# A change to a kernel

A Trainium2 kernel in raw Bass. Each change is traced through the code before it is run; then its result is given, and at the end why.

## The inputs

The reference program's inputs, by name, type and shape:

~~~text
x: float32 [2, 256, 128]
ctx_1024: float32 [2, 512, 128]
mask_1x1xSxS2_ik1: int32 [1, 1, 256, 512]
L0_attn_Wq: float32 [128, 1024]
L0_attn_bq: float32 [1024]
L0_attn_Wk: float32 [128, 1024]
L0_attn_bk: float32 [1024]
L0_attn_Wv: float32 [128, 1024]
L0_attn_bv: float32 [1024]
L0_attn_Wo: float32 [1024, 128]
L0_attn_bo: float32 [128]
L0_xattn_Wq: float32 [128, 128]
L0_xattn_bq: float32 [128]
L0_xattn_Wk: float32 [128, 128]
L0_xattn_bk: float32 [128]
L0_xattn_Wv: float32 [128, 128]
L0_xattn_bv: float32 [128]
L0_xattn_Wo: float32 [128, 128]
L0_xattn_bo: float32 [128]
L0_ffn_gate_w: float32 [128, 8]
L0_ffn_w_gate: float32 [8, 128, 256]
L0_ffn_w_up: float32 [8, 128, 256]
L0_ffn_w_down: float32 [8, 256, 128]
L0_ffn_ws_gate: float32 [128, 256]
L0_ffn_ws_up: float32 [128, 256]
L0_ffn_ws_down: float32 [256, 128]
~~~

## The kernel

This version passes the check below. Parts that the changes do not touch are left out, as marked.

~~~python
from contextlib import ExitStack
import concourse.bass as bass
from concourse import mybir
F32 = mybir.dt.float32
BF16 = mybir.dt.bfloat16
ALU = mybir.AluOpType
ACT = mybir.ActivationFunctionType
AX = mybir.AxisListType
P = 128
B, S, D = 2, 256, 128
C = S // P
NC_ = B * C
T = B * S
H1, HD1 = 16, 64
NP = H1 // 2
H2, HD2 = 16, 8
SK = 512
KC = SK // P
TK = B * SK
PARTS = 3
KSTACK = PARTS * PARTS * HD2
HG = 4
NG = H2 // HG
CW = P // HG
NE, FF = 8, 256
# ... lines 26 to 28 left out
BANK = 512
SCALE1 = 1.0 / 8.0
SCALE2 = float(HD2) ** -0.5
PT_SLOTS = 6
PT_BANK, O_BANK, MID_BANK = 4, 6, 7
N_SELF = B * NP
# ... lines 35 to 54 stand in the diff
def index_of(kind, which):
    return [x[:2] for x in ITEMS].index((kind, which))
def build(nc, a, out):
    with ExitStack() as ctx:
        def sb(name, shape, dt=F32):
            return ctx.enter_context(nc.sbuf_tensor(name, shape, dt))
        def sem(name):
            return ctx.enter_context(nc.semaphore(name))
        ps = ctx.enter_context(nc.psum_tensor("ps", [P, 8, BANK], F32))
        ident = sb("ident", [P, P])
        x_in = sb("x_in", [P, NC_, D])
        x_bo = sb("x_bo", [P, NC_, D])
        x1 = sb("x1", [P, NC_, D])
        x1_bo = x_bo
        x2 = x_in
        bo1 = sb("bo1", [P, D])
        bo2 = sb("bo2", [P, D])
        stats = sb("stats", [P, NC_, 6])
        mean_var = sb("mean_var", [P, NC_, 2])
        var_eps = sb("var_eps", [P, NC_])
        minus_half = sb("minus_half", [P, NC_])
        rstd = sb("rstd", [P, NC_])
        x_hat = sb("x_hat", [P, NC_, D])
        x_hat_t = sb("x_hat_t", [P, T])
        w_in1 = sb("w_in1", [P, 3, H1 * HD1])
        wq1, wk1, wv1 = (w_in1[:, i, :] for i in range(3))
        wo1 = sb("wo1", [P, NP, D])
        biases = sb("biases", [P, 3 * NP + 2])
        bias1 = biases[:, 0:3 * NP].rearrange("p (i n) -> p i n", i=3)
        bias2 = biases[:, 3 * NP:3 * NP + 2]
        bq1_s = sb("bq1_s", [P, NP])
        q1_t = sb("q1_t", [P, NP, T])
        k1_t = sb("k1_t", [P, NP, T])
        v1 = sb("v1", [P, NC_, H1 * HD1])
        o1_t = sb("o1_t", [P, NP, T])
# ... lines 90 to 96 left out
        k2_parts = prob1_flat[:, 0:PARTS * TK // 2].bitcast(BF16).rearrange("p (j t) -> p j t", j=PARTS)
        mask_in = prob1_t_flat[:, 0:C * SK].bitcast(mybir.dt.int32).rearrange("p (c k) -> p c k", c=C)
        ctx_in = prob1_t_flat[:, C * SK:C * SK + B * KC * D].rearrange("p (c d) -> p c d", d=D)
        context = sb("context", [P, 3, TK])
        ctx_t, k2_t, k2_rest = (context[:, i, :] for i in range(3))
        wq2 = sb("wq2", [P, D])
        wk2 = sb("wk2", [P, D])
        wv2 = sb("wv2", [P, D])
        wo2 = sb("wo2", [P, NG, D])
# ... lines 106 to 109 left out
        q2_parts = sb("q2_parts", [P, PARTS, S], BF16)
        k2_stack = sb("k2_stack", [KSTACK, H2, TK], BF16)
        q2_stack = sb("q2_stack", [KSTACK, H2, T], BF16)
        v2 = sb("v2", [P, B * KC, H2, CW])
# ... lines 114 to 121 left out
        prob2 = [attn_tile(*x).rearrange("p (c k) -> p c k", c=C) for x in ((q1_t, 2), (q1_t, 3), (k1_t, 0))]
        prob2_t = [attn_tile(k1_t, 1)]
# ... lines 124 to 126 left out
        o2_t = k1_t[:, 4:8, :]
# ... lines 128 to 130 left out
        wd = v1[:, :, :].rearrange("p c n -> p (c n)")[:, 0:(NE + 1) * FC * D]\
# ... lines 132 to 134 left out
        y_part = [k1_t[:, 2 + i, 0:C * D].rearrange("p (c n) -> p c n", c=C) for i in (0, 1)]
        acc = k1_t[:, 0, :].rearrange("p (c n) -> p c n", c=NC_)
        y_out = k1_t[:, 1, :].rearrange("p (c n) -> p c n", c=NC_)
        rank = sb("rank", [P, NC_, NE])
        logit = sb("logit", [P, NC_, NE])
        gate_e = sb("gate_e", [P, NC_, NE])
        gate_s = sb("gate_s", [P, NC_, NE])
        pick = sb("pick", [P, NC_, NE])
        pick1 = sb("pick1", [P, NC_, NE])
        pick2 = sb("pick2", [P, NC_, NE])
        rest = sb("rest", [P, NC_, NE])
        w_e = sb("w_e", [P, NC_, NE])
        col = sb("col", [P, 6, NC_])
        k2_dram = nc.dram_tensor("k2_dram", [PARTS, D, TK], BF16, kind="Internal").ap()
        q2_dram = nc.dram_tensor("q2_dram", [B, PARTS, D, S], BF16, kind="Internal").ap()
        d_x, d_ctx, d_wk2, d_wv2, d_wq2 = map(sem, ("d_x", "d_ctx", "d_wk2", "d_wv2", "d_wq2"))
        d_wq1, d_wk1, d_wv1, d_wo1 = map(sem, ("d_wq1", "d_wk1", "d_wv1", "d_wo1"))
        d_bias, d_mask, d_bo, d_pad, d_ffn, d_wd = map(sem, ("d_bias", "d_mask", "d_bo", "d_pad", "d_ffn", "d_wd"))
        d_kdram, d_kstack, d_out = map(sem, ("d_kdram", "d_kstack", "d_out"))
        d_qdram = [sem(f"d_qdram{b}") for b in range(B)]
# ... lines 155 to 160 stand in the diff
        s_var, s_rstd, s_xhat, s_xhat_ps, s_xhat_t = map(sem, ("s_var", "s_rstd", "s_xhat", "s_xhat_ps", "s_xhat_t"))
        s_kparts, s_qparts, s_maskadd = map(sem, ("s_kparts", "s_qparts", "s_maskadd"))
        s_xbo, s_x1, s_x1bo, s_x2 = map(sem, ("s_xbo", "s_x1", "s_x1bo", "s_x2"))
        s_score1, s_low1, s_exp1, s_rec1, s_norm1 = map(sem, ("s_score1", "s_low1", "s_exp1", "s_rec1", "s_norm1"))
        s_turn1, s_pt1, s_pv1, s_o1 = map(sem, ("s_turn1", "s_pt1", "s_pv1", "s_o1"))
        s_wo, s_q2ps = map(sem, ("s_wo", "s_q2ps"))
        s_wide2 = sem("s_wide2")
        s_score2, s_low2, s_exp2, s_rec2 = map(sem, ("s_score2", "s_low2", "s_exp2", "s_rec2"))
        s_turn2a, s_turn2b, s_pt2a, s_pt2b = map(sem, ("s_turn2a", "s_turn2b", "s_pt2a", "s_pt2b"))
        s_orec_ps, s_orec, s_o2 = map(sem, ("s_orec_ps", "s_orec", "s_o2"))
        s_logit, s_lshift, s_gexp, s_we = map(sem, ("s_logit", "s_lshift", "s_gexp", "s_we"))
        s_g, s_u, s_silu, s_hid, s_y, s_ypart, s_acc = map(sem, (
# ... lines 173 to 177 left out
        def _(sp):
            def load(dst, src, s):
                sp.dma_start(dst, src).then_inc(s, 16)
            load(x_in[:, :, :], chunks(a["x"]), d_x)
            load(ctx_in, chunks(a["ctx_1024"]), d_ctx)
            load(wk2[:, :], a["L0_xattn_Wk"], d_wk2)
            load(wq1, a["L0_attn_Wq"], d_wq1)
            load(wk1, a["L0_attn_Wk"], d_wk1)
            load(wv2[:, :], a["L0_xattn_Wv"], d_wv2)
            load(wv1, a["L0_attn_Wv"], d_wv1)
            load(mask_in, a["mask_1x1xSxS2_ik1"].rearrange("a b (c p) k -> p (a b c) k", p=P), d_mask)
            load(wq2[:, :], a["L0_xattn_Wq"], d_wq2)
            load(wo1[:, :, :], a["L0_attn_Wo"].rearrange("(p r) n -> r p n", r=P), d_wo1)
# ... lines 191 to 201 stand in the diff
            load(wu[:, NE, :], a["L0_ffn_ws_up"], d_ffn)
            load(gate_w[:, :], a["L0_ffn_gate_w"], d_ffn)
            for b in range(B):
# ... lines 205 to 215 stand in the diff
                    load(wd[:, NE, :, :], a["L0_ffn_ws_down"].rearrange("(f r) n -> r f n", r=P), d_wd)
            out_c = chunks(out)
            for b in range(B):
                sp.wait_ge(s_ypart, (b + 1) * (NE + 1))
                load(out_c[:, b * C:(b + 1) * C, :], y_out[:, b * C:(b + 1) * C, :], d_out)
            sp.wait_ge(d_out, 16 * B)
        @block.gpsimd
        def _(pool):
            chain = [0]
            def link(ins):
                chain[0] += 1
                ins.then_inc(s_pool, 1)
# ... lines 228 to 232 left out
            def reciprocal_std(k, first, count):
                pool.wait_ge(s_var, k + 1)
                link(nc.gpsimd.tensor_scalar(var_eps[:, first:first + count], mean_var[:, first:first + count, 1],
                                             EPS, None, ALU.add))
                nc.gpsimd.tensor_tensor(rstd[:, first:first + count], var_eps[:, first:first + count],
                                        minus_half[:, first:first + count], ALU.pow).then_inc(s_rstd, 1)
            reciprocal_std(0, 0, NC_)
            nc.gpsimd.memset(wo2[:, :, :], 0.0).then_inc(s_pad0, 1)
# ... lines 241 to 244 left out
            pool.dma_start(bo1[:, :], a["L0_attn_bo"].rearrange("(o n) -> o n", o=1).to_broadcast([P, D])).then_inc(d_bo, 16)
            pool.dma_start(bo2[:, :], a["L0_xattn_bo"].rearrange("(o n) -> o n", o=1).to_broadcast([P, D])).then_inc(d_bo, 16)
            pool.wait_ge(s_pad0, 2)
            for g in range(HG):
                rows = slice(CW * g, CW * g + HD2)
                pool.dma_start(wo2[rows, :, :], a["L0_xattn_Wo"].rearrange("(k g d) n -> g d k n", g=HG, d=HD2)[g]
# ... lines 251 to 255 left out
            for c in range(NC_):
                nc.gpsimd.tensor_tensor(x_bo[:, c, :], x_in[:, c, :], bo1[:, :], ALU.add).then_inc(s_xbo, 1)
            def add_bo2(b):
                pool.wait_ge(s_x1, b + 1)
                for c in range(b * C, (b + 1) * C):
                    nc.gpsimd.tensor_tensor(x1_bo[:, c, :], x1[:, c, :], bo2[:, :], ALU.add).then_inc(s_x1bo, 1)
# ... lines 262 to 274 left out
            def divide2(k):
# ... lines 276 to 278 left out
                link(nc.gpsimd.tensor_tensor(o, o_rec[:, 0, :], o_rec[:, 1, :], ALU.mult))
                nc.gpsimd.tensor_scalar(o, o, bv2[:, hg:hg + 1], None, ALU.add).then_inc(s_o2, 1)
            pool.wait_ge(d_pad, 32 * HG)
            for g in range(LAST_G + 2):
                n = g - N_SELF
                if n >= HG and n % HG == 0 and n <= N_CROSS:
# ... lines 285 to 296 stand in the diff
            for i in range(N_FFN):
                b, k = divmod(i, NE + 1)
                if 1 <= k < NE:
                    pool.wait_ge(s_ypart, i + 1)
                    if k > 1:
                        pool.wait_ge(s_acc, b * (NE - 1) + k - 1)
                    sums = acc[:, b * C:(b + 1) * C, :]
                    nc.gpsimd.tensor_tensor(sums, sums, y_part[k % 2], ALU.add).then_inc(s_acc, 1)
        @block.scalar
        def _(act):
            act.dma_start(biases[:, :], a["biases"]).then_inc(d_bias, 16)
            act.wait_ge(d_bias, 16)
            nc.scalar.mul(bq1_s[:, :], bias1[:, 0, :], -SCALE1).then_inc(s_bq, 1)
            def evacuate(j, kind, which):
                act.wait_ge(s_item, j + 1)
                bank = ps[:, j % 8, :]
                if kind == "ctx_t":
                    ins = nc.scalar.copy(ctx_t[:, which * BANK:(which + 1) * BANK], bank)
                elif kind == "kx":
                    ins = nc.scalar.activation(k2_t[:, which * BANK:(which + 1) * BANK], bank, ACT.Identity,
                                               bias=bias2[:, 1:2])
                elif kind == "vx":
                    if which == 0:
                        act.wait_ge(s_const, 1 + NE)
                    ins = nc.scalar.copy(v2[:, which * KC:(which + 1) * KC, :, 0:HD2],
                                         bank.rearrange("p (c h d) -> p c h d", c=KC, h=H2))
                elif kind == "x_t":
                    ins = nc.scalar.copy(x_hat_t[:, :], bank)
                elif kind == "q":
                    if which == 0:
# ... lines 327 to 335 stand in the diff
                    evacuate(j, kind, which)
            def x_hat_evac(k, b):
                act.wait_ge(s_xhat_ps, k)
                nc.scalar.copy(x_hat_t[:, b * S:(b + 1) * S], ps[:, MID_BANK, 0:S]).then_inc(s_xhat_t, 1)
# ... lines 340 to 350 stand in the diff
            def exp1(s):
                for r in range(2):
                    act.wait_ge(s_low1, 2 * s + r + 1)
                    if s >= 2:
                        act.wait_ge(s_rec1, 2 * (s - 2) + r + 1)
                    if s >= 3:
                        act.wait_ge(s_turn1, 2 * (s - 3) + r + 1)
                    for c in range(C):
                        e = nc.scalar.activation(prob1[:, s % 3, r, c * S:(c + 1) * S],
                                                 ps[:, 2 * (s % 2) + r, c * S:(c + 1) * S], ACT.Exp,
# ... lines 361 to 363 left out
            def exp2(n):
                for c in range(C):
# ... lines 366 to 368 left out
                    if n % HG == 0 and c == 0 and n >= 2 * HG:
                        act.wait_ge(s_rec2, n // HG - 1)
                    nc.scalar.activation(prob2[n % 3][:, c, :], score2[n % 2][:, c, :], ACT.Exp,
                                         bias=low2[:, n % 2, c:c + 1], scale=-1.0,
                                         accum_out=sum2[:, n // HG % 2, c, n % HG:n % HG + 1]
# ... lines 374 to 379 stand in the diff
                    exp2(n)
                if 0 <= g - LAG_V < N_SELF:
                    b, p = divmod(g - LAG_V, NP)
                    act.wait_ge(s_pv1, g - LAG_V + 1)
                    nc.scalar.activation(o1_t[:, p, b * S:(b + 1) * S], ps[:, O_BANK, 0:S], ACT.Identity,
                                         bias=bias1[:, 2, p:p + 1]).then_inc(s_o1, 1)
                if 0 <= n - LAG_T < N_CROSS:
                    act.wait_ge(s_turn2b, n - LAG_T + 1)
                    nc.scalar.copy(prob2_t[(n - LAG_T) % PT_SLOTS][:, 2:4, :],
                                   ps[:, PT_BANK + 1, :].rearrange("p (k t) -> p k t", k=2)).then_inc(s_pt2b, 1)
                if n >= 2 * HG and n % HG == 0:
                    k = n // HG - 2
                    act.wait_ge(s_orec_ps, k + 1)
                    if k >= 1:
# ... lines 394 to 408 stand in the diff
            pe.wait_ge(s_ident, 1)
            for j, (kind, which, _) in enumerate(ITEMS):
                bank = ps[:, j % 8, :]
                if j >= 8:
                    engine, value = evacuated(j - 8)
                    pe.wait_ge(s_ev[engine], value)
                if kind == "ctx_t":
                    if which == 0:
                        pe.wait_ge(d_ctx, 16)
                    for c in range(KC):
                        last = turn(bank[:, c * P:(c + 1) * P], ctx_in[:, which * KC + c, :], ident[:, :])
                elif kind == "kx":
                    if which == 0:
                        pe.wait_ge(d_wk2, 16)
                        pe.wait_ge(s_ev["act"], 2)
                    last = mm(bank, wk2[:, :], ctx_t[:, which * BANK:(which + 1) * BANK], start=True, stop=True)
                elif kind == "vx":
                    if which == 0:
                        pe.wait_ge(d_wv2, 16)
                    for c in range(KC):
                        t = (which * KC + c) * P
                        last = mm(bank[:, c * P:(c + 1) * P], ctx_t[:, t:t + P], wv2[:, :], start=True, stop=True)
                elif kind == "x_t":
# ... lines 432 to 450 stand in the diff
                    pe.wait_ge(d_wo1, 16)
                pe.wait_ge(s_o1, NP * (b + 1))
                t = b * S + c * P
                for p in range(NP):
                    last = mm(ps[:, MID_BANK, c * P:(c + 1) * P], o1_t[:, p, t:t + P], wo1[:, p, :],
                              start=p == 0, stop=p == NP - 1)
                if c == C - 1:
                    last.then_inc(s_wo, 1)
            def out_proj2(b):
# ... lines 460 to 464 left out
                for c in range(C):
                    t = b * S + c * P
                    for hg in range(NG):
                        last = mm(ps[:, MID_BANK, c * P:(c + 1) * P], o2_t[:, hg, t:t + P], wo2[:, hg, :],
                                  start=hg == 0, stop=hg == NG - 1)
                last.then_inc(s_wo, 1)
            def turn_x_hat(k, b):
                pe.wait_ge(s_xhat, k + 1)
                for c in range(C):
                    last = turn(ps[:, MID_BANK, c * P:(c + 1) * P], x_hat[:, b * C + c, :], ident[:, :])
                last.then_inc(s_xhat_ps, 1)
            def query2(b):
# ... lines 477 to 479 left out
                mm(ps[:, MID_BANK, S:2 * S], wq2[:, :], x_hat_t[:, b * S:(b + 1) * S],
                   start=True, stop=True).then_inc(s_q2ps, 1)
            def gate(b):
# ... lines 483 to 485 left out
                for c in range(C):
                    t = b * S + c * P
                    last = mm(ps[:, MID_BANK, S + c * NE:S + (c + 1) * NE], x_hat_t[:, t:t + P], gate_w[:, :],
                              start=True, stop=True)
                last.then_inc(s_logit, 1)
            def between(what):
                kind, b, c = what
                if kind == "wo":
                    out_proj1(b, c)
                elif kind == "turn":
                    turn_x_hat(1 + b, b)
                elif kind == "q":
                    query2(b)
                elif kind == "wo2":
                    out_proj2(b)
                elif kind == "turn2":
                    turn_x_hat(3 + b, b)
                elif kind == "gate":
                    gate(b)
            def scores1(s):
                b, p = divmod(s, NP)
                for r in range(2):
# ... lines 508 to 510 left out
                    for c in range(C):
                        last = mm(ps[:, 2 * (s % 2) + r, c * S:(c + 1) * S],
                                  q1_t[rows, p, b * S + c * P:b * S + (c + 1) * P],
                                  k1_t[rows, p, b * S:(b + 1) * S], start=True, stop=True)
                    last.then_inc(s_score1, 1)
            def values1(s):
                b, p = divmod(s, NP)
# ... lines 518 to 520 left out
                for c in range(C):
                    for r in range(2):
                        h = 2 * p + r
                        last = mm(ps[HD1 * r:HD1 * (r + 1), O_BANK, 0:S],
                                  v1[:, b * C + c, h * HD1:(h + 1) * HD1],
                                  prob1_t[:, s % 2, r, c * S:(c + 1) * S], start=c == 0, stop=c == C - 1)
                last.then_inc(s_pv1, 1)
            def turn1(s):
                for r in range(2):
# ... lines 530 to 535 stand in the diff
                                        prob1[:, s % 3, r, c * S + i * P:c * S + (i + 1) * P], ident[:, :])
                    last.then_inc(s_turn1, 1)
            def scores2(n):
                b, h = divmod(n, H2)
# ... lines 540 to 546 stand in the diff
                    else:
                        pe.wait_ge(s_exp1, 2 * (N_SELF - 2 + n) + c + 1)
                    t = b * S + c * P
                    mm(ps[:, 2 * (n % 2) + c, :], q2_stack[:, h, t:t + P],
                       k2_stack[:, h, b * SK:(b + 1) * SK], start=True, stop=True).then_inc(s_score2, 1)
            def values2(k, half):
                b, hg = divmod(k, NG)
                if half == 0:
# ... lines 555 to 558 left out
                    else:
                        pe.wait_ge(s_o1, N_SELF)
                for kc in (2 * half, 2 * half + 1):
                    for g in range(HG):
                        mm(ps[CW * g:CW * (g + 1), O_BANK, 0:S], v2[:, b * KC + kc, HG * hg + g, :],
                           prob2_t[(HG * k + g) % PT_SLOTS][:, kc, :], start=kc == 0, stop=kc == KC - 1)
                if half == 1:
                    pe.wait_ge(s_wide2, k + 1)
                    for c in range(C):
                        last = turn(ps[:, O_BANK, S + c * P:S + (c + 1) * P], rec2_wide[:, k % 2, c, :], ident[:, :])
                    last.then_inc(s_orec_ps, 1)
            def turn2(n):
                pe.wait_ge(s_exp2, C * (n + 1))
                for half, done, free in ((0, s_turn2a, s_pt2a), (1, s_turn2b, s_pt2b)):
                    if n >= 1:
                        pe.wait_ge(free, n)
                    else:
                        pe.wait_ge(s_pt1, 2 * N_SELF)
                    for k2 in range(2):
                        kc = 2 * half + k2
                        for c in range(C):
# ... lines 580 to 593 stand in the diff
                    values2(n // HG - 1, n % HG - LAG_T)
                if 0 <= g - LAG_T < N_SELF:
# ... lines 596 to 603 stand in the diff
            for i in range(N_FFN + 1):
                if i < N_FFN:
                    b, k = divmod(i, NE + 1)
                    e, rows = (k - 1) % (NE + 1), slice(b * S, (b + 1) * S)
                    if i >= 2:
                        pe.wait_ge(s_silu, i - 1)
                    for f in range(FC):
                        last = mm(ps[:, i % 2, f * S:(f + 1) * S], wg[:, e, f * P:(f + 1) * P], x_hat_t[:, rows],
                                  start=True, stop=True)
                    last.then_inc(s_g, 1)
                    if i >= 2:
                        pe.wait_ge(s_hid, i - 1)
                    for f in range(FC):
                        last = mm(ps[:, 2 + i % 2, f * S:(f + 1) * S], wu[:, e, f * P:(f + 1) * P], x_hat_t[:, rows],
                                  start=True, stop=True)
                    last.then_inc(s_u, 1)
                if i >= 1:
# ... lines 621 to 623 left out
                    pe.wait_ge(s_hid, i)
                    if i >= 3:
                        pe.wait_ge(s_ypart, i - 2)
                    for c in range(C):
                        for f in range(FC):
                            last = mm(ps[:, 4 + (i - 1) % 2, c * P:(c + 1) * P],
# ... lines 630 to 637 stand in the diff
            def link(ins):
# ... lines 639 to 651 stand in the diff
                    ins = nc.vector.tensor_scalar(x_hat[:, c, :], src[:, c, :], mean_var[:, c, 0:1],
# ... lines 653 to 658 stand in the diff
                link(nc.vector.tensor_tensor(rest_, full, parts[:, 0, :], ALU.subtract))
                link(nc.vector.tensor_copy(parts[:, 1, :], rest_))
                return nc.vector.tensor_tensor(parts[:, 2, :], rest_, parts[:, 1, :], ALU.subtract)
            dve.wait_ge(d_bias, 16)
            for j, (kind, which, engine) in enumerate(ITEMS):
                if engine != "dve":
# ... lines 665 to 675 stand in the diff
                    split(k2_t, k2_rest, k2_parts).then_inc(s_kparts, 1)
                if (kind, which) == ("k", 4):
                    dve.wait_ge(d_mask, 16)
                    nc.vector.tensor_scalar(mask_add[:, :, :], mask_in, 0, MASKED, ALU.is_equal, ALU.mult
                                            ).then_inc(s_maskadd, 1)
            def residual(k, b, dst, src, done):
                dve.wait_ge(s_wo, k + 1)
                ins = nc.vector.tensor_tensor(dst[:, b * C:(b + 1) * C, :],
                                              ps[:, MID_BANK, 0:C * P].rearrange("p (c n) -> p c n", c=C),
                                              src[:, b * C:(b + 1) * C, :], ALU.add)
                ins.then_inc(done, 1)
# ... lines 687 to 709 stand in the diff
            def wide(i, b):
                return col[:, i, rows_of(b)].unsqueeze(2).to_broadcast([P, C, NE])
            def shift_logits(b):
                cs = rows_of(b)
                dve.wait_ge(s_logit, b + 1)
                link(v.tensor_copy(logit[:, cs, :],
                                   ps[:, MID_BANK, S:S + C * NE].rearrange("p (c e) -> p c e", c=C)))
                link(v.tensor_reduce(col[:, 0, cs], logit[:, cs, :], AX.X, ALU.max))
                v.tensor_tensor(logit[:, cs, :], logit[:, cs, :], wide(0, b), ALU.subtract).then_inc(s_lshift, 1)
            def gate_weights(b):
                cs = rows_of(b)
                dve.wait_ge(s_gexp, b + 1)
                link(v.tensor_reduce(col[:, 1, cs], gate_e[:, cs, :], AX.X, ALU.add))
                link(v.reciprocal(col[:, 2, cs], col[:, 1, cs]))
                link(v.tensor_tensor(gate_s[:, cs, :], gate_e[:, cs, :], wide(2, b), ALU.mult))
                def first_largest(values, to):
                    link(v.tensor_reduce(col[:, 3, cs], values, AX.X, ALU.max))
                    link(v.tensor_tensor(pick[:, cs, :], values, wide(3, b), ALU.is_equal))
                    link(v.tensor_tensor(pick[:, cs, :], pick[:, cs, :], rank[:, cs, :], ALU.mult))
                    link(v.tensor_reduce(col[:, 4, cs], pick[:, cs, :], AX.X, ALU.max))
                    link(v.tensor_tensor(to, pick[:, cs, :], wide(4, b), ALU.is_equal))
                first_largest(gate_s[:, cs, :], pick1[:, cs, :])
                link(v.scalar_tensor_tensor(out=rest[:, cs, :], in0=pick1[:, cs, :], scalar=-2.0,
                                            in1=gate_s[:, cs, :], op0=ALU.mult, op1=ALU.add))
                first_largest(rest[:, cs, :], pick2[:, cs, :])
                link(v.tensor_tensor(pick[:, cs, :], pick1[:, cs, :], pick2[:, cs, :], ALU.add))
                link(v.tensor_tensor(pick[:, cs, :], pick[:, cs, :], gate_s[:, cs, :], ALU.mult))
                link(v.tensor_reduce(col[:, 5, cs], pick[:, cs, :], AX.X, ALU.add))
                link(v.tensor_scalar(col[:, 5, cs], col[:, 5, cs], 1e-20, None, ALU.add))
                link(v.reciprocal(col[:, 0, cs], col[:, 5, cs]))
                link(v.tensor_tensor(w_e[:, cs, :], pick[:, cs, :], wide(0, b), ALU.mult))
            def low_scores1(s):
                for r in range(2):
                    dve.wait_ge(s_score1, 2 * s + r + 1)
                    nc.vector.tensor_reduce(low1[:, s % 2, r, :],
                                            ps[:, 2 * (s % 2) + r, :].rearrange("p (c i) -> p c i", c=C),
                                            AX.X, ALU.min).then_inc(s_low1, 1)
            def low_scores2(n):
                for c in range(C):
                    dve.wait_ge(s_score2, C * n + c + 1)
                    if n >= 2:
                        dve.wait_ge(s_exp2, C * (n - 2) + c + 1)
                    nc.vector.tensor_tensor_reduce(out=score2[n % 2][:, c, :], in0=ps[:, 2 * (n % 2) + c, :],
                                                   in1=mask_add[:, c, :], scale=1.0, scalar=3e38,
                                                   op0=ALU.add, op1=ALU.min, accum_out=low2[:, n % 2, c:c + 1]
                                                   ).then_inc(s_low2, 1)
            dve.wait_ge(s_maskadd, 1)
# ... lines 757 to 762 stand in the diff
                    low_scores2(n)
                if 1 <= g <= N_SELF:
                    for r in range(2):
                        dve.wait_ge(s_exp1, 2 * (g - 1) + r + 1)
                        nc.vector.reciprocal(rec1[:, (g - 1) % 2, r, :], sum1[:, (g - 1) % 2, r, :]
                                             ).then_inc(s_rec1, 1)
                if n >= HG and n % HG == 0 and n <= N_CROSS:
                    k = n // HG - 1
                    dve.wait_ge(s_exp2, C * n)
                    nc.vector.reciprocal(rec2[:, k % 2, :, :], sum2[:, k % 2, :, :]).then_inc(s_rec2, 1)
                if 0 <= g - LAG_T < N_SELF:
                    for r in range(2):
                        dve.wait_ge(s_turn1, 2 * (g - LAG_T) + r + 1)
                        nc.vector.tensor_copy(prob1_t[:, g % 2, r, :], ps[:, PT_BANK + r, :]).then_inc(s_pt1, 1)
                if 0 <= n - LAG_T < N_CROSS:
# ... lines 778 to 785 stand in the diff
                b, k = divmod(i, NE + 1)
                cs = rows_of(b)
                dve.wait_ge(s_y, i + 1)
                if k == 0:
                    v.tensor_tensor(acc[:, cs, :], bank_y(i), x2[:, cs, :], ALU.add).then_inc(s_ypart, 1)
                elif k < NE:
                    if k >= 3:
                        dve.wait_ge(s_acc, b * (NE - 1) + k - 2)
                    v.tensor_tensor(y_part[k % 2], bank_y(i), w_e[:, cs, k - 1:k].to_broadcast([P, C, D]),
                                    ALU.mult).then_inc(s_ypart, 1)
                else:
                    dve.wait_ge(s_acc, (b + 1) * (NE - 1))
                    for c in range(C):
                        ins = v.scalar_tensor_tensor(out=y_out[:, b * C + c, :], in0=bank_y(i)[:, c, :],
                                                     scalar=w_e[:, b * C + c, k - 1:k], in1=acc[:, b * C + c, :],
                                                     op0=ALU.mult, op1=ALU.add)
                    ins.then_inc(s_ypart, 1)
            for i in range(N_FFN + 1):
                if i < N_FFN:
                    dve.wait_ge(s_silu, i + 1)
                    dve.wait_ge(s_u, i + 1)
                    if i >= 2:
                        dve.wait_ge(s_y, i - 1)
                    v.tensor_tensor(hid[i % 2], silu[i % 2].rearrange("p (f t) -> p f t", f=FC),
                                    ps[:, 2 + i % 2, :].rearrange("p (f t) -> p f t", f=FC), ALU.mult
# ... lines 811 to 822 stand in the diff
INPUTS += ["L0_ffn_" + w for w in ("gate_w", "w_gate", "w_up", "w_down", "ws_gate", "ws_up", "ws_down")]
def kernel(**inputs):
    import numpy as np
    import concourse.bacc as bacc
    from concourse.bass_utils import run_bass_kernel_spmd
# ... lines 828 to 834 stand in the diff
    for name in INPUTS:
        array = np.ascontiguousarray(laid[name])
        arrays[f"in_{name}"] = array
        aps[name] = nc.dram_tensor(f"in_{name}", array.shape, mybir.dt.from_np(array.dtype), kind="ExternalInput").ap()
    out = nc.dram_tensor("out", (B, S, D), F32, kind="ExternalOutput").ap()
    build(nc, aps, out)
    return run_bass_kernel_spmd(nc, [arrays], core_ids=[0]).results[0]["out"]
~~~

## The check

Each version is built for the chip and then run in the instruction-level simulator with its race detector on. The run must end, and the outputs must be finite and agree with the reference within bounds. A version can fail by a data race, a semaphore race, a deadlock, NaN or inf, wrong values, a read of memory that it has not written, or a refusal by the build. The simulator fills memory that was never written with NaN and refuses most reads of bytes that still belong to an earlier tile.

## Change 1, to the kernel above

~~~diff
--- before.py
+++ after.py
@@ -35,20 +35,43 @@
 N_CROSS = B * H2
 LAG_T, LAG_V = 2, 3
 LAST_G = N_SELF + N_CROSS + LAG_V
-BETWEEN = {11: ("wo", 0, 0), 12: ("wo", 0, 1), 13: ("turn", 0, 0), 14: ("q", 0, 0),
-           N_SELF + 3: ("wo", 1, 0), N_SELF + 4: ("wo", 1, 1), N_SELF + 7: ("turn", 1, 0), N_SELF + 9: ("q", 1, 0),
-           N_SELF + 22: ("wo2", 0, 0), N_SELF + 25: ("turn2", 0, 0), N_SELF + 27: ("gate", 0, 0)}
+BETWEEN = {
+    11: [("wo", 0, 0), ("wo", 0, 1), ("residual", 0, 0)],
+    12: [("x_hat", 0, 0), ("turn", 0, 0), ("turned", 0, 0)],
+    13: [("q", 0, 0), ("parts", 0, 0)],
+    N_SELF + 3: [("wo", 1, 0)],
+    N_SELF + 4: [("wo", 1, 1)],
+    N_SELF + 5: [("residual", 1, 0)],
+    N_SELF + 6: [("x_hat", 1, 0)],
+    N_SELF + 7: [("turn", 1, 0), ("turned", 1, 0)],
+    N_SELF + 8: [("q", 1, 0)],
+    N_SELF + 9: [("parts", 1, 0)],
+    N_SELF + 22: [("wo2", 0, 0)],
+    N_SELF + 23: [("residual2", 0, 0)],
+    N_SELF + 24: [("x_hat2", 0, 0)],
+    N_SELF + 25: [("turn2", 0, 0), ("turned2", 0, 0)],
+    N_SELF + 27: [("gate", 0, 0)],
+    N_SELF + 28: [("shift", 0, 0)],
+    N_SELF + 29: [("gate_exp", 0, 0)],
+}
 N_FFN = B * (NE + 1)
-FFN_BETWEEN = {0: ("wo2", 1, 0), 3: ("turn2", 1, 0), 4: ("gate", 1, 0)}
+FFN_BETWEEN = {
+    0: [("wo2", 1, 0), ("residual2", 1, 0)],
+    1: [("x_hat2", 1, 0), ("weights", 0, 0)],
+    2: [("turn2", 1, 0), ("turned2", 1, 0)],
+    3: [("gate", 1, 0)],
+    4: [("shift", 1, 0), ("gate_exp", 1, 0)],
+    6: [("weights", 1, 0)],
+}
 def items():
     out = [("ctx_t", 0, "act"), ("ctx_t", 1, "act"), ("kx", 0, "act"), ("kx", 1, "act"),
            ("vx", 0, "act"), ("vx", 1, "act"), ("x_t", 0, "act")]
     for p in range(NP):
         out += [("q", p, "act"), ("k", p, "dve")]
-    for c in range(NC_):
-        out += [("v", (c, 0), "act"), ("v", (c, 1), "dve")]
     return out
 ITEMS = items()
+V_BANKS = (4, 5, 6, 7)
+V_ITEMS = {g: [(c, half) for c in (2 * g, 2 * g + 1) for half in (0, 1)] for g in range(NC_ // 2)}
 def evacuated(j):
     engine = ITEMS[j][2]
     return engine, sum(1 for x in ITEMS[:j + 1] if x[2] == engine)
@@ -155,6 +178,8 @@
         d_qstack = [sem(f"d_qstack{b}") for b in range(B)]
         s_pad0, s_const, s_ident = map(sem, ("s_pad0", "s_const", "s_ident"))
         s_dve, s_pool = map(sem, ("s_dve", "s_pool"))
+        s_v = sem("s_v")
+        s_vev = {0: sem("s_vev_act"), 1: sem("s_vev_dve")}
         s_item = sem("s_item")
         s_ev = {"act": sem("s_ev_act"), "dve": sem("s_ev_dve")}
         s_bq = sem("s_bq")
@@ -191,11 +216,11 @@
             sp.wait_ge(s_kparts, 1)
             load(k2_dram.rearrange("j r t -> r j t"), k2_parts, d_kdram)
             sp.wait_ge(d_kdram, 16)
-            for i in range(PARTS):
-                for j in range(PARTS):
-                    r = (i * PARTS + j) * HD2
-                    load(k2_stack[r:r + HD2, :, :], k2_dram[j].rearrange("(h d) t -> d h t", d=HD2), d_kstack)
-            sp.wait_ge(s_item, len(ITEMS))
+            for j in range(PARTS):
+                for i in range(PARTS):
+                    r = (j * PARTS + i) * HD2
+                    load(k2_stack[r:r + HD2, :, :], k2_dram[j].rearrange("(d h) t -> d h t", d=HD2), d_kstack)
+            sp.wait_ge(s_v, NC_ * 2)
             load(wg[:, 0:NE, :], a["L0_ffn_w_gate"].rearrange("e d f -> d e f"), d_ffn)
             load(wu[:, 0:NE, :], a["L0_ffn_w_up"].rearrange("e d f -> d e f"), d_ffn)
             load(wg[:, NE, :], a["L0_ffn_ws_gate"], d_ffn)
@@ -205,11 +230,10 @@
                 sp.wait_ge(s_qparts, b + 1)
                 load(q2_dram[b].rearrange("i r t -> r i t"), q2_parts[:, :, :], d_qdram[b])
                 sp.wait_ge(d_qdram[b], 16)
-                for i in range(PARTS):
-                    for j in range(PARTS):
-                        r = (i * PARTS + j) * HD2
-                        load(q2_stack[r:r + HD2, :, b * S:(b + 1) * S],
-                             q2_dram[b, i].rearrange("(h d) t -> d h t", d=HD2), d_qstack[b])
+                for j in range(PARTS):
+                    r = j * PARTS * HD2
+                    load(q2_stack[r:r + PARTS * HD2, :, b * S:(b + 1) * S],
+                         q2_dram[b].rearrange("i (d h) t -> (i d) h t", d=HD2), d_qstack[b])
                 if b == 0:
                     sp.wait_ge(s_pv1, N_SELF)
                     load(wd[:, 0:NE, :, :], a["L0_ffn_w_down"].rearrange("e (f r) n -> r e f n", r=P), d_wd)
@@ -285,12 +309,12 @@
                     widen(n // HG - 1)
                 if 1 <= g <= N_SELF:
                     divide1(g - 1)
-                what = BETWEEN.get(g)
-                if what and what[0] == "wo" and what[2] == 1:
-                    reciprocal_std(1 + what[1], what[1] * C, C)
-                    add_bo2(what[1])
-                if what and what[0] == "wo2":
-                    reciprocal_std(3 + what[1], what[1] * C, C)
+                for kind, b, _ in BETWEEN.get(g, ()):
+                    if kind == "residual":
+                        reciprocal_std(1 + b, b * C, C)
+                        add_bo2(b)
+                    elif kind == "residual2":
+                        reciprocal_std(3 + b, b * C, C)
                 if n >= 2 * HG and n % HG == 0 and n <= N_CROSS + HG:
                     divide2(n // HG - 2)
             reciprocal_std(4, C, C)
@@ -327,9 +351,6 @@
                         act.wait_ge(s_bq, 1)
                     ins = nc.scalar.activation(q1_t[:, which, :], bank, ACT.Identity,
                                                bias=bq1_s[:, which:which + 1], scale=-SCALE1)
-                else:
-                    c, half = which
-                    ins = nc.scalar.copy(v1[:, c, half * BANK:(half + 1) * BANK], bank)
                 ins.then_inc(s_ev["act"], 1)
             for j, (kind, which, engine) in enumerate(ITEMS):
                 if engine == "act":
@@ -340,11 +361,11 @@
             act.wait_ge(d_kdram, 16)
             def between(what):
                 kind, b, _ = what
-                if kind == "turn":
+                if kind == "turned":
                     x_hat_evac(1 + b, b)
-                elif kind == "turn2":
+                elif kind == "turned2":
                     x_hat_evac(3 + b, b)
-                elif kind == "gate":
+                elif kind == "gate_exp":
                     act.wait_ge(s_lshift, b + 1)
                     nc.scalar.activation(gate_e[:, b * C:(b + 1) * C, :], logit[:, b * C:(b + 1) * C, :], ACT.Exp
                                          ).then_inc(s_gexp, 1)
@@ -374,6 +395,10 @@
                                          ).then_inc(s_exp2, 1)
             for g in range(LAST_G + 2):
                 n = g - N_SELF
+                for i, (c, half) in enumerate(V_ITEMS.get(g, ())):
+                    if half == 0:
+                        act.wait_ge(s_v, len(V_BANKS) * g + i + 1)
+                        nc.scalar.copy(v1[:, c, 0:BANK], ps[:, V_BANKS[i], :]).then_inc(s_vev[0], 1)
                 if g < N_SELF:
                     exp1(g)
                 if 0 <= n < N_CROSS:
@@ -394,15 +419,15 @@
                         act.wait_ge(s_o2, k)
                     nc.scalar.copy(o_rec[:, :, :], ps[:, O_BANK, :].rearrange("p (a t) -> p a t", a=2)
                                    ).then_inc(s_orec, 1)
-                if g in BETWEEN:
-                    between(BETWEEN[g])
+                for what in BETWEEN.get(g, ()):
+                    between(what)
             for i in range(N_FFN):
                 act.wait_ge(s_g, i + 1)
                 if i >= 2:
                     act.wait_ge(s_hid, i - 1)
                 nc.scalar.activation(silu[i % 2], ps[:, i % 2, :], ACT.Silu).then_inc(s_silu, 1)
-                if i in FFN_BETWEEN:
-                    between(FFN_BETWEEN[i])
+                for what in FFN_BETWEEN.get(i, ()):
+                    between(what)
         @block.tensor
         def _(pe):
             mm, turn = nc.tensor.matmul, nc.tensor.transpose
@@ -432,19 +457,13 @@
                     pe.wait_ge(s_xhat, 1)
                     for c in range(NC_):
                         last = turn(bank[:, c * P:(c + 1) * P], x_hat[:, c, :], ident[:, :])
-                elif kind in "qk":
+                else:
                     if which == 0:
                         pe.wait_ge(d_wq1 if kind == "q" else d_wk1, 16)
                     if kind == "q" and which == 0:
                         pe.wait_ge(s_ev["act"], evacuated(index_of("x_t", 0))[1])
                     w = wq1 if kind == "q" else wk1
                     last = mm(bank, w[:, which * P:(which + 1) * P], x_hat_t[:, :], start=True, stop=True)
-                else:
-                    c, half = which
-                    if which == (0, 0):
-                        pe.wait_ge(d_wv1, 16)
-                    last = mm(bank, x_hat_t[:, c * P:(c + 1) * P], wv1[:, half * BANK:(half + 1) * BANK],
-                              start=True, stop=True)
                 last.then_inc(s_item, 1)
             def out_proj1(b, c):
                 if b == 0:
@@ -530,6 +549,8 @@
                     pe.wait_ge(s_norm1, 2 * s + r + 1)
                     if s >= 1:
                         pe.wait_ge(s_pt1, 2 * (s - 1) + r + 1)
+                    else:
+                        pe.wait_ge(s_vev[r], NC_)
                     for c in range(C):
                         for i in range(C):
                             last = turn(ps[:, PT_BANK + r, i * S + c * P:i * S + (c + 1) * P],
@@ -540,7 +561,7 @@
                 if n == 0:
                     pe.wait_ge(d_kstack, 16 * PARTS * PARTS)
                 if h == 0:
-                    pe.wait_ge(d_qstack[b], 16 * PARTS * PARTS)
+                    pe.wait_ge(d_qstack[b], 16 * PARTS)
                 for c in range(C):
                     if n >= 2:
                         pe.wait_ge(s_low2, C * (n - 2) + c + 1)
@@ -580,14 +601,27 @@
                             last = turn(ps[:, PT_BANK + half, k2 * S + c * P:k2 * S + (c + 1) * P],
                                         prob2[n % 3][:, c, kc * P:(kc + 1) * P], ident[:, :])
                     last.then_inc(done, 1)
-            pe.wait_ge(s_ev["act"], evacuated(index_of("v", (NC_ - 1, 0)))[1])
-            pe.wait_ge(s_ev["dve"], evacuated(index_of("v", (NC_ - 1, 1)))[1])
+            def values_of_tokens(g):
+                for i, (c, half) in enumerate(V_ITEMS[g]):
+                    if g == 0:
+                        if i == 0:
+                            pe.wait_ge(d_wv1, 16)
+                    else:
+                        pe.wait_ge(s_vev[half], 2 * (g - 1) + i // 2 + 1)
+                    mm(ps[:, V_BANKS[i], :], x_hat_t[:, c * P:(c + 1) * P],
+                       wv1[:, half * BANK:(half + 1) * BANK], start=True, stop=True).then_inc(s_v, 1)
+            pe.wait_ge(s_ev["act"], evacuated(index_of("q", NP - 1))[1])
+            pe.wait_ge(s_ev["dve"], evacuated(index_of("k", NP - 1))[1])
             for g in range(LAST_G + 1):
                 n = g - N_SELF
                 if g < N_SELF:
                     scores1(g)
                 if 0 <= n < N_CROSS:
                     scores2(n)
+                if g in V_ITEMS:
+                    values_of_tokens(g)
+                for what in BETWEEN.get(g, ()):
+                    between(what)
                 if 0 <= g - LAG_V < N_SELF:
                     values1(g - LAG_V)
                 if n >= HG + LAG_T and n % HG >= LAG_T:
@@ -596,8 +630,6 @@
                     turn1(g - LAG_T)
                 if 0 <= n - LAG_T < N_CROSS:
                     turn2(n - LAG_T)
-                if g in BETWEEN:
-                    between(BETWEEN[g])
             pe.wait_ge(s_low2, C * N_CROSS)
             pe.wait_ge(s_pt2a, N_CROSS)
             pe.wait_ge(s_pt2b, N_CROSS)
@@ -630,8 +662,8 @@
                                       hid[(i - 1) % 2][:, f, c * P:(c + 1) * P], wd[:, e, f, :],
                                       start=f == 0, stop=f == FC - 1)
                     last.then_inc(s_y, 1)
-                if i in FFN_BETWEEN:
-                    between(FFN_BETWEEN[i])
+                for what in FFN_BETWEEN.get(i, ()):
+                    between(what)
         @block.vector
         def _(dve):
             chain = [0]
@@ -639,13 +671,14 @@
                 chain[0] += 1
                 ins.then_inc(s_dve, 1)
                 dve.wait_ge(s_dve, chain[0])
-            def normalise(k, src, first, count):
+            def statistics(k, src, first, count):
                 for c in range(first, first + count):
                     ins = nc.vector.bn_stats(stats[:, c, :], src[:, c, :])
                 link(ins)
                 for c in range(first, first + count):
                     ins = nc.vector.bn_aggr(mean_var[:, c, :], stats[:, c, :])
                 ins.then_inc(s_var, 1)
+            def normalise(k, src, first, count):
                 dve.wait_ge(s_var, k + 1)
                 dve.wait_ge(s_rstd, k + 1)
                 for c in range(first, first + count):
@@ -653,6 +686,7 @@
                                                   rstd[:, c:c + 1], ALU.subtract, ALU.mult)
                 ins.then_inc(s_xhat, 1)
             dve.wait_ge(d_x, 16)
+            statistics(0, x_in, 0, NC_)
             normalise(0, x_in, 0, NC_)
             def split(full, rest_, parts):
                 link(nc.vector.tensor_copy(parts[:, 0, :], full))
@@ -665,11 +699,7 @@
                     continue
                 dve.wait_ge(s_item, j + 1)
                 bank = ps[:, j % 8, :]
-                if kind == "k":
-                    ins = nc.vector.tensor_scalar(k1_t[:, which, :], bank, bias1[:, 1, which:which + 1], None, ALU.add)
-                else:
-                    c, half = which
-                    ins = nc.vector.tensor_copy(v1[:, c, half * BANK:(half + 1) * BANK], bank)
+                ins = nc.vector.tensor_scalar(k1_t[:, which, :], bank, bias1[:, 1, which:which + 1], None, ALU.add)
                 ins.then_inc(s_ev["dve"], 1)
                 if (kind, which) == ("k", 1):
                     dve.wait_ge(s_ev["act"], evacuated(index_of("kx", 1))[1])
@@ -687,23 +717,29 @@
                 dve.wait_ge(done, b + 1)
             def between(what):
                 kind, b, c = what
-                if kind == "wo" and c == C - 1:
+                if kind == "residual":
                     dve.wait_ge(s_xbo, C * (b + 1))
                     residual(b, b, x1, x_bo, s_x1)
+                    statistics(1 + b, x1, b * C, C)
+                elif kind == "x_hat":
                     normalise(1 + b, x1, b * C, C)
-                elif kind == "q":
+                elif kind == "parts":
                     dve.wait_ge(s_q2ps, b + 1)
                     if b >= 1:
                         dve.wait_ge(d_qdram[b - 1], 16)
                     link(nc.vector.tensor_scalar(q2_t[:, :], ps[:, MID_BANK, S:2 * S], bias2[:, 0:1], -SCALE2,
                                                  ALU.add, ALU.mult))
                     split(q2_t[:, :], q2_rest[:, :], q2_parts).then_inc(s_qparts, 1)
-                elif kind == "wo2":
+                elif kind == "residual2":
                     dve.wait_ge(s_x1bo, C * (b + 1))
                     residual(2 + b, b, x2, x1_bo, s_x2)
+                    statistics(3 + b, x2, b * C, C)
+                elif kind == "x_hat2":
                     normalise(3 + b, x2, b * C, C)
-                elif kind == "gate":
+                elif kind == "shift":
                     shift_logits(b)
+                elif kind == "weights":
+                    gate_weights(b)
             v = nc.vector
             def rows_of(b):
                 return slice(b * C, (b + 1) * C)
@@ -757,6 +793,10 @@
             dve.wait_ge(s_const, 1 + NE)
             for g in range(LAST_G + 1):
                 n = g - N_SELF
+                for i, (c, half) in enumerate(V_ITEMS.get(g, ())):
+                    if half == 1:
+                        dve.wait_ge(s_v, len(V_BANKS) * g + i + 1)
+                        nc.vector.tensor_copy(v1[:, c, BANK:2 * BANK], ps[:, V_BANKS[i], :]).then_inc(s_vev[1], 1)
                 if g < N_SELF:
                     low_scores1(g)
                 if 0 <= n < N_CROSS:
@@ -778,8 +818,8 @@
                     dve.wait_ge(s_turn2a, n - LAG_T + 1)
                     nc.vector.tensor_copy(prob2_t[(n - LAG_T) % PT_SLOTS][:, 0:2, :],
                                           ps[:, PT_BANK, :].rearrange("p (k t) -> p k t", k=2)).then_inc(s_pt2a, 1)
-                if g in BETWEEN:
-                    between(BETWEEN[g])
+                for what in BETWEEN.get(g, ()):
+                    between(what)
             def bank_y(i):
                 return ps[:, 4 + i % 2, 0:C * D].rearrange("p (c n) -> p c n", c=C)
             def outputs(i):
@@ -811,12 +851,8 @@
                                     ).then_inc(s_hid, 1)
                 if i >= 1:
                     outputs(i - 1)
-                if i in FFN_BETWEEN:
-                    between(FFN_BETWEEN[i])
-                if i == 1:
-                    gate_weights(0)
-                if i == 6:
-                    gate_weights(1)
+                for what in FFN_BETWEEN.get(i, ()):
+                    between(what)
 INPUTS = ["x", "ctx_1024", "mask_1x1xSxS2_ik1", "biases"]
 INPUTS += ["L0_attn_" + w for w in ("Wq", "Wk", "Wv", "Wo", "bo")]
 INPUTS += ["L0_xattn_" + w for w in ("Wq", "Wk", "Wv", "Wo", "bv", "bo")]
@@ -828,7 +864,9 @@
     nc = bacc.Bacc("TRN2", target_bir_lowering=False, num_devices=1)
     laid = dict(inputs)
     columns = [np.asarray(inputs["L0_attn_" + w]).reshape(NP, P).T for w in ("bq", "bk", "bv")]
-    columns += [np.asarray(inputs["L0_xattn_" + w]).reshape(P, 1) for w in ("bq", "bk")]
+    columns += [np.asarray(inputs["L0_xattn_" + w]).reshape(H2, HD2).T.reshape(P, 1) for w in ("bq", "bk")]
+    for w in ("L0_xattn_Wq", "L0_xattn_Wk"):
+        laid[w] = np.asarray(inputs[w]).reshape(D, H2, HD2).transpose(0, 2, 1).reshape(D, D)
     laid["biases"] = np.concatenate(columns, axis=1)
     laid["L0_xattn_bv"] = np.asarray(inputs["L0_xattn_bv"]).reshape(NG, HG, HD2).transpose(1, 2, 0)
     arrays, aps = {}, {}
~~~

### Trace

1. The diff, hunk by hunk.
- Tables: `BETWEEN` and `FFN_BETWEEN` become lists of finer tasks; `ITEMS` loses the v items, which become `V_ITEMS` over `V_BANKS` 4 to 7.
- Semaphores: `s_v` and `s_vev` for halves 0 and 1 are new.
- SP: `k2_stack` row order is now part-major, with a "(d h)" split; the FFN load waits on `s_v` instead of `s_item`; `q2_stack` takes 3 loads of 24 rows in place of 9.
- Pool: `reciprocal_std` and `add_bo2` hang on "residual" and "residual2".
- ACT: the v evacuation moves into the g loop; "turned" and "gate_exp" replace "turn" and "gate".
- PE: the v branch is removed, `turn1(0)` waits `s_vev`, `d_qstack` count becomes 48, `values_of_tokens` is new, and `between` moves from the end of the body to before `values1`.
- DVE: `statistics` is split from `normalise`, v copies move into the loop, and the tasks are renamed.
- Host: the Wq, Wk and bq, bk columns of cross attention are permuted.

2. Are banks 4 to 7 free when `values_of_tokens(0)` writes them? `ITEMS` has 7 + 16 = 23 entries, and j = 15 to 22 are the last users of the eight banks. PE waits for q7's ACT count and k7's DVE count before the g loop. Each engine evacuates in order, so all eight banks are read out. Closed by the `index_of("q", NP - 1)` and `index_of("k", NP - 1)` waits.

3. The v pipeline. At g=0 the four matmuls fill banks 4, 5, 6, 7 and raise `s_v` to 4. ACT waits 1 and 3, DVE waits 2 and 4. At g=1 PE waits `s_vev[0]`>=1, `s_vev[1]`>=1, `s_vev[0]`>=2, `s_vev[1]`>=2, exactly the four copies of the first trip; then `s_v` reaches 8, with waits 5 and 7, 6 and 8. `turn1(0)`, at g=2, waits `s_vev[r]`>=4 for r=0 and r=1, which frees banks 4 to 7 and makes all of `v1` present. `values1(0)` runs at g=3, so bank 6 and `v1` are ordered, and bank 7 is first used again at g=11. Each matmul is [128, 512] fp32, one bank, with `start=True`. These counts agree.

4. Does SP's wait on `s_v` still cover the old wait? `s_v`>=8 is the last v matmul, later on PE than every item matmul; the Trainium skill states that matmuls complete in program order. The old bound, `len(ITEMS)`, also ended with the last v matmul. The aliases of `wg` and `wu` stand in lines left out, but the covered point in PE's stream is no earlier than before.

5. The stacks. k2: row block (j*3+i)*8 holds part j, for all i. q2: block j starts at j*24 and holds parts i=0..2 with 8 rows each, so row (j*3+i)*8+d holds part i. The contraction over 72 rows sums q_i·k_j over all nine pairs. In `i (d h) t -> (i d) h t`, the step of i is 128·256 elements, equal to 8 steps of d at 16·256, so the merge is regular. The three q loads give 48, the number waited on. The host moves column h*8+d to d*16+h for both weights and both bias columns, matching "(d h)". Values are consistent.

6. Now `between` on PE. The new order of a PE trip is `scores1`, `scores2`, `values_of_tokens`, `between`, `values1`, `values2`, `turn1(g - LAG_T)`, `turn2`. DVE still runs its `between` last, after the copies that wait on `s_turn1` and `s_turn2a`. Can a PE task wait for a DVE task of the same g? At g=11, PE runs `out_proj1(0,0)` and `out_proj1(0,1)`, which wait `s_o1`>=8. ACT raises the eighth at its g=10 from `values1(7)`, issued by PE at g=10. No cycle there. DVE's "residual" of g=11 waits `s_wo`>=1, which PE gives in that trip without waiting on DVE's "residual".

7. At g=12 the list is `[("x_hat", 0, 0), ("turn", 0, 0), ("turned", 0, 0)]`. PE ignores "x_hat" and calls `turn_x_hat(1, 0)`, whose first line is `pe.wait_ge(s_xhat, k + 1)`, that is, `s_xhat`>=2. `s_xhat` rises once per `normalise`. The initial `normalise(0, ...)` gives 1; the second comes from DVE's "x_hat" task at the end of DVE's g=12 trip.

8. What must DVE pass in g=12 first? `low_scores1(12)` needs `scores1(12)`, which PE issued before its `between`: passed. The reciprocals need `s_exp1` for s=11, from ACT's g=11: no dependence on the blocked task. Then `0 <= 12 - 2 < 16` holds, and DVE executes `dve.wait_ge(s_turn1, 2 * (g - LAG_T) + r + 1)`, which is 21 for r=0. `turn1` raises `s_turn1` twice per call; `turn1(0)` to `turn1(9)`, issued by PE at g=2 to 11, give 20. The 21st comes from `turn1(10)`, which PE issues in g=12 after `between`.

9. So PE waits for `s_xhat`=2 before it can issue `turn1(10)`, and DVE waits for `turn1(10)` before it can issue the `normalise` that raises `s_xhat` to 2. Could another engine break the cycle? Only `normalise` on DVE increments `s_xhat`, and only `turn1` on PE increments `s_turn1`. Each engine's stream is issued in order, and a wait blocks what follows it. The skill's queue description lets only weight loads pull ahead on TensorE, not a transpose past a wait. The cycle does not depend on timing.

10. Do the other lists have the same shape? "x_hat" is at N_SELF+6 and "turn" at +7, so PE's wait at +7 needs DVE's trip +6, whose `s_turn2a` wait is for `turn2(4)`, issued by PE in trip +6. That is open. "x_hat2" at +24 and "turn2" at +25 are likewise a trip apart, and `FFN_BETWEEN` has them at 1 and 2. At g=13, PE's "q" presumably waits for ACT's "turned" of g=12 (its waits are left out), and "parts" on DVE follows "q" on PE, a safe direction. Only g=12 puts a DVE producer and its PE consumer in one trip.

11. `statistics` split. Its `s_var` increment stands before Pool's `reciprocal_std` in the same task "residual", and `normalise` waits `s_var` and `s_rstd` with the same k. DVE does not need `s_rstd` until the next trip, and no earlier error arises from it.

12. Weighing. The bank handover, stack layout and counts close. The one fault is the cycle at g=12 between PE's `s_xhat`>=2 and DVE's `s_turn1`>=21, certain on every schedule and met midway through self attention, before any output exists. No race or wrong value was found ahead of it. The forecast is that the run stops there, with PE and DVE waiting on each other.

Verdict before the run: it deadlocks (chance of passing: 3 in 100).

### Result

The version deadlocked.

~~~text
DeadlockException: Deadlock detected!
simulate(): machine quiescent with 25 timeline(s) still parked — deadlock:
  core 0 I-1211: parked on SemWait { wait: SyncWait { sync_type: semaphore, id: 136, ant_name: Some("s_xhat"), wait_mode: sem_ge_imm, wait_value: Some(2), wait_reg: None }, receive_overhead_ns: 29 }
  core 0 I-198: parked on SemWait { wait: SyncWait { sync_type: semaphore, id: 149, ant_name: Some("s_rec1"), wait_mode: sem_ge_imm, wait_value: Some(25), wait_reg: None }, receive_overhead_ns: 35 }
[cut]
~~~

## Trying a fix

Steps 7 to 9 found it: I-1211's `s_xhat` >= 2 is PE's wait in trip 12; `s_rec1` >= 25 is downstream, likely Pool's `divide1(12)`; the rest is cut. The turn must leave the normalising trip; delaying it keeps `statistics` and `normalise` apart.

~~~diff
--- before.py
+++ after.py
@@ -38,6 +38,7 @@
 BETWEEN = {
     11: [("wo", 0, 0), ("wo", 0, 1), ("residual", 0, 0)],
-    12: [("x_hat", 0, 0), ("turn", 0, 0), ("turned", 0, 0)],
-    13: [("q", 0, 0), ("parts", 0, 0)],
+    12: [("x_hat", 0, 0)],
+    13: [("turn", 0, 0), ("turned", 0, 0)],
+    14: [("q", 0, 0), ("parts", 0, 0)],
     N_SELF + 3: [("wo", 1, 0)],
     N_SELF + 4: [("wo", 1, 1)],
~~~

PE can now issue `turn1(10)` in trip 12, so DVE reaches `normalise` before PE needs it in trip 13. ACT's "turned" precedes PE's "q" in trip 14, and "parts" follows it there, two trips before `scores2(0)` needs the stack. Counts and task order are unchanged. The remaining risk is a race or a left-out wait in the later, not yet simulated cross attention and FFN trips; their printed producers and consumers close. Chance of passing: 88 in 100.

The patched version passed the check.

The run confirms that putting the turn one trip after "x_hat" ends the deadlock; on a chip it was not run. The patch cures the cycle and keeps PE's early `between` and the split of `statistics`. It gives up one trip of lead: "parts" now ends at 14, two trips before `scores2(0)`. "The turn must leave the normalising trip" is too strong: by the printed waits the turn could stay in trip 12 if PE ran it after `turn1(10)`, or "x_hat" could move to 11. Pool's `divide1(12)`, and the wait that puts ACT's "turned" before PE's "q", were guesses at left-out lines.

## Why change 1 failed

The deciding rule is from the code: a wait blocks everything later in its engine's stream, so a consumer may not stand ahead of an instruction that its own producer's engine needs first.

In the first kernel two things each protected these lines: "turn" stood at g=13, after the `normalise` of g=12, and PE ran `between` last, after `turn1`. The change took away both. A chip would hang too (not run); the Trainium skill's page on debugging hangs lists unsatisfiable semaphore waits as a cause.

The trace in hindsight. Steps 6 to 9 decided it, and their recount holds. Step 5's merge, step 3's bank handover and step 11's split are in the patched version unchanged, and it passed, so the simulator objects to none of them. Step 10 guessed at the left-out waits of `query2`, and step 4 left the aliases of `wg` and `wu` unseen; neither bears on the cycle.

To carry over. When tasks are moved within a per-engine software-pipelined loop, take each producer and its consumer, in one trip or across trips, and check whether the producer's engine must first pass a wait that is satisfied, directly or through another engine, only by something that the consumer's engine does after the consumer.
